# A change to a kernel

A Trainium2 kernel in Tile for eight cores. Each change is traced through the code before it is run; then its result is given, and at the end why.

## The inputs

From the reference program:

~~~python
kernel_name = 'mk_xattn_ffn_d1_seqx_r4_8832a4'
~~~

The reference program's inputs, by name, type and shape, before any split over the cores:

~~~text
x: bfloat16 [16, 128, 256]
ctx_1024: bfloat16 [16, 128, 256]
L0_xattn_w_q: bfloat16 [256, 256]
L0_xattn_b_q: bfloat16 [256]
L0_xattn_w_k: bfloat16 [256, 256]
L0_xattn_b_k: bfloat16 [256]
L0_xattn_w_v: bfloat16 [256, 256]
L0_xattn_b_v: bfloat16 [256]
L0_xattn_w_o: bfloat16 [256, 256]
L0_xattn_b_o: bfloat16 [256]
L0_ffn_W_fc: bfloat16 [1024, 256]
L0_ffn_W_proj: bfloat16 [256, 1024]
~~~

## The kernel

This version passes the check below.

~~~python
from contextlib import ExitStack
import concourse.tile as tile
from concourse import bass, mybir
from concourse.libnrt import (
    PhysicalAddress,
    get_dma_mask_from_physical,
    logical_to_physical_core_id,
)
CORES = 8
EPS = 1e-5
ALL = ("core_a", "core_b", "hbm")
def input_shard_spec():
    return {
        "x": (ALL, None, None), "ctx_1024": (ALL, None, None),
        "L0_ffn_W_fc": (ALL, None), "L0_ffn_W_proj": (None, ALL),
    }
def lif_thresholds(beta=0.9, steps=5):
    def count(y):
        mem, n = 0.0, 0
        for _ in range(steps):
            mem = beta * mem + y - (1.0 if mem > 1.0 else 0.0)
            n += mem > 1.0
        return n
    out = []
    for k in range(1, steps + 1):
        lo, hi = 0.0, 4.0
        for _ in range(80):
            mid = 0.5 * (lo + hi)
            lo, hi = (lo, mid) if count(mid) >= k else (mid, hi)
        out.append(lo)
    return out
def kernel(tc: tile.TileContext, ins: dict, outs: list) -> None:
    nc = tc.nc
    bf, f16, f32, i32 = mybir.dt.bfloat16, mybir.dt.float16, mybir.dt.float32, mybir.dt.int32
    Alu, Act = mybir.AluOpType, mybir.ActivationFunctionType
    P, D, H, F, NB = 128, 256, 16, 1024, 2
    S5 = 5.0
    out = outs[0]
    with (
        tc.sbuf_pool(name="const", bufs=1) as cp,
        tc.sbuf_pool(name="work", bufs=2) as wp,
        tc.psum_pool(name="psum", bufs=1) as ps,
    ):
        ring, taken = list(range(8)), [0]
        def bank(shape, dt=f32, at=None):
            if at is None:
                at = ring.pop(0)
                ring.append(at)
            taken[0] += 1
            return ps.tile(shape, dt, name=f"s{taken[0]}", offset=2048 * at)
        def vcopy(dst, src):
            nc.vector.tensor_copy(dst, src)
        def acopy(dst, src):
            nc.scalar.copy(dst, src)
        def mm(dst, lhsT, rhs, start=True, stop=True, **kw):
            nc.tensor.matmul(dst, lhsT=lhsT, rhs=rhs, start=start, stop=stop, **kw)
        with tc.manual_schedule(), ExitStack() as ctx_stack:
            def load(name, ap, shape):
                t = cp.tile(shape, bf, name=name)
                nc.sync.dma_start(out=t[:], in_=ap)
                return t
            def wload(n):
                return load(n, ins["L0_xattn_" + n][:, :].rearrange("(c p) d -> p c d", p=P), [P, 2, D])
            x = load("x_sb", ins["x"][:, :, :].rearrange("b s d -> s b d"), [P, NB, D])
            ctx = load("ctx_sb", ins["ctx_1024"][:, :, :].rearrange("b s d -> s b d"), [P, NB, D])
            wk, wq = wload("w_k"), wload("w_q")
            wfc = load("wfc", ins["L0_ffn_W_fc"][:, :], [P, 1, D])
            wpr = load("wpr", ins["L0_ffn_W_proj"][:, :].rearrange("(c p) f -> p c f", p=P), [P, 2, P])
            wv, wo = wload("w_v"), wload("w_o")
            bqk = cp.tile([P, D], bf, name="bqk")
            bv = cp.tile([P, D], bf, name="bv")
            bo = cp.tile([P, D], bf, name="bo")
            def bload(eng, t, i, n):
                eng.dma_start(out=t[i:i + 1, :], in_=ins["L0_xattn_" + n][:].unsqueeze(0))
            junk = cp.tile([P, D], bf, name="junk")
            nc.vector.memset(junk[:], 0.5)
            for t in (bqk, bv):
                nc.vector.memset(t[:].bitcast(mybir.dt.uint32), 0)
            ident = cp.tile([P, P], bf, name="ident")
            nc.gpsimd.memset(ident[:], 1.0)
            nc.gpsimd.affine_select(
                out=ident[:], in_=ident[:], pattern=[[1, P]], compare_op=Alu.is_equal,
                fill=0.0, base=0, channel_multiplier=-1,
            )
            pidx = cp.tile([P, 1], i32, name="pidx")
            nc.gpsimd.iota(pidx[:], pattern=[[0, 1]], base=0, channel_multiplier=1)
            bload(nc.gpsimd, bqk, 0, "b_k")
            bload(nc.gpsimd, bqk, 1, "b_q")
            bload(nc.gpsimd, bv, 0, "b_v")
            nc.gpsimd.dma_start(out=bo[:], in_=ins["L0_xattn_b_o"][:].unsqueeze(0).to_broadcast([P, D]))
            def warm(n, cols=D, at=None):
                wt = bank([P, D], at=at)
                for _ in range(n):
                    mm(wt[:, :cols], junk[:, :P], junk[:, :cols])
            warm(11)
            mhalf = cp.tile([P, 1], f32, name="mhalf")
            nc.vector.memset(mhalf[:], -0.5)
            V = cp.tile([P, NB, H + 2, 17], bf, name="V")
            nc.vector.memset(V[:, :, :, 16:17], 1.0)
            nc.vector.memset(V[:, :, H:, :], 1.0)
            pbit = cp.tile([P, 1], i32, name="pbit")
            nc.vector.tensor_scalar(pbit[:], pidx[:], 16, None, Alu.bitwise_and)
            mask = cp.tile([P, 2], f32, name="mask")
            nc.vector.tensor_scalar(mask[:, 1:2], pbit[:], 0.25 / 16, None, Alu.mult)
            nc.vector.tensor_scalar(mask[:, 0:1], mask[:, 1:2], -1.0, 0.25, Alu.mult, Alu.add)
            parity = cp.tile([P, 2], f32, name="parity")
            nc.vector.tensor_scalar(parity[:], mask[:], 4.0, None, Alu.mult)
            cen = cp.tile([P, 2, D], bf, name="cen")
            nc.vector.memset(cen[:], -1.0 / D)
            for c in range(2):
                nc.vector.tensor_scalar(cen[:, c, c * P:(c + 1) * P], ident[:], -1.0 / D, None, Alu.add)
            ident5 = cp.tile([P, P], bf, name="ident5")
            nc.vector.tensor_scalar(ident5[:], ident[:], S5, None, Alu.mult)
            wmine = cp.tile([P, 4, P], bf, name="wmine")
            wall = cp.tile([P, CORES, 4 * P], bf, name="wall")
            every = [cp.tile([P, CORES - 1, D], bf, name=f"every{b}") for b in range(NB)]
            cc = ctx_stack.enter_context(tc.collective(
                replica_groups=[list(range(CORES))], shared_outs=[t[:] for t in (wall, *every)], sems=1 + NB))
            stats = cp.tile([P, NB, 6], f32, name="stats")
            mv = cp.tile([P, NB, 2], f32, name="mv")
            rstd = cp.tile([P, NB], f32, name="rstd")
            xn = cp.tile([P, NB, D], bf, name="xn")
            xc = cp.tile([P, NB, D], bf, name="xc")
            for b in range(NB):
                nc.vector.bn_stats(stats[:, b, :], x[:, b, :])
                nc.vector.bn_aggr(mv[:, b, :], stats[:, b, :])
                nc.vector.tensor_scalar(rstd[:, b:b + 1], mv[:, b, 1:2], EPS, None, Alu.add)
                nc.gpsimd.tensor_tensor(rstd[:, b:b + 1], rstd[:, b:b + 1], mhalf[:], Alu.pow)
            def norm_apply(b):
                nc.vector.tensor_scalar(
                    xn[:, b, :], x[:, b, :], mv[:, b, 0:1], rstd[:, b:b + 1], Alu.subtract, Alu.mult
                )
            def transposed(dst, src, rs, cs, copy, at=None):
                pt = bank([P, len(cs), len(rs), P], bf, at)
                for i, c in enumerate(cs):
                    for j, r in enumerate(rs):
                        nc.tensor.transpose(pt[:, i, j, :], src[:, r, c * P:(c + 1) * P], ident[:])
                to = dst[:, cs[0]:cs[-1] + 1, rs[0] * P:(rs[-1] + 1) * P]
                if copy is None:
                    return lambda eng: eng(to, pt[:].rearrange("p c r q -> p c (r q)"))
                copy(to, pt[:].rearrange("p c r q -> p c (r q)"))
            def sq(name):
                return cp.tile([P, 2, D], bf, name=name)
            ctxT, xnT, wkT, wqT, wvT, woC = (
                sq(n) for n in ("ctxT", "xnT", "wkT", "wqT", "wvT", "woC"))
            K = cp.tile([P, 2, D], bf, name="K")
            Q = cp.tile([P, 2, 2, D], bf, name="Q")
            kept = {}
            def keep(name, b, shape, dt=bf):
                if (name, b) not in kept:
                    kept[name, b] = cp.tile(shape, dt, name=f"{name}{b}")
                return kept[name, b]
            def bsl(b):
                return slice(b * P, (b + 1) * P)
            def proj(pt, wT, actT, bias, b, c):
                mm(pt, bqk[:, c * P:(c + 1) * P], pick(bias), True, False)
                for k in range(2):
                    mm(pt, wT[:, k, c * P:(c + 1) * P], actT[:, k, bsl(b)], False, k == 1)
            def kproj(b, copy):
                kt = bank([P, 2, P])
                for c in range(2):
                    proj(kt[:, c, :], wkT, ctxT, 0, b, c)
                copy(K[:, :, bsl(b)], kt[:])
            def qproj(b, c, eng):
                qt = bank([P, P])
                proj(qt[:], wqT, xnT, 1, b, c)
                if eng == "v":
                    nc.vector.tensor_tensor(
                        Q[:, c, :, bsl(b)], qt[:].unsqueeze(1).to_broadcast([P, 2, P]),
                        mask[:].unsqueeze(2).to_broadcast([P, 2, P]), Alu.mult)
                else:
                    for i in range(2):
                        nc.scalar.mul(Q[:, c, i, bsl(b)], qt[:], mask[:, i:i + 1])
            def qproj_both(b):
                qt = bank([P, 2, P])
                for c in range(2):
                    proj(qt[:, c, :], wqT, xnT, 1, b, c)
                nc.vector.tensor_tensor(
                    Q[:, :, :, bsl(b)], qt[:].unsqueeze(2).to_broadcast([P, 2, 2, P]),
                    mask[:].unsqueeze(1).unsqueeze(3).to_broadcast([P, 2, 2, P]), Alu.mult)
            E = {}
            def scores(b, j):
                sc = bank([P, 2, 2, P])
                for c in range(2):
                    mm(sc[:, c, :, :], K[32 * j:32 * j + 32, c, bsl(b)], Q[32 * j:32 * j + 32, c, :, bsl(b)],
                       tile_position=(32 * j, 0))
                e = cp.tile([P, 2, 2, P], bf, name=f"e{b}{j}")
                nc.scalar.activation(e[:], sc[:], Act.Exp)
                E[b, j] = e
            def values():
                vt = bank([P, NB, D])
                for b in range(NB):
                    mm(vt[:, b, :], pick(0), bv[:], True, False)
                    for k in range(2):
                        mm(vt[:, b, :], ctxT[:, k, bsl(b)], wvT[:, k, :], False, k == 1)
                def scaled(b):
                    to, frm = V[:, b, 0:H, 0:16], vt[:, b, :].rearrange("p (h e) -> p h e", e=16)
                    if b:
                        nc.scalar.mul(to, frm, S5)
                    else:
                        nc.vector.tensor_scalar(to, frm, S5, None, Alu.mult)
                return scaled
            def pick(i):
                return ident[:, i:i + 1].to_broadcast([P, P])
            thetas = lif_thresholds()
            heads = cp.tile([P, 2, 8], bf, name="heads")
            for i, scale in enumerate((1.0 / 64, 1.0)):
                nc.gpsimd.memset(heads[:, i, :], scale)
            for base, step, sign in ((0, 16, -1), (15, 16, 1)):
                nc.gpsimd.affine_select(
                    out=heads[:], in_=heads[:], pattern=[[0, 2], [sign * step, 8]], compare_op=Alu.is_ge,
                    fill=0.0, base=base, channel_multiplier=-sign,
                )
            ones = cp.tile([P, 1], bf, name="ones")
            nc.gpsimd.memset(ones[:], 1.0)
            mean_w = cp.tile([P, 1], bf, name="mean_w")
            nc.gpsimd.memset(mean_w[:], 1.0 / D)
            transposed(ctxT, ctx, (0, 1), (0, 1), acopy)
            transposed(wkT, wk, (0, 1), (0, 1), acopy)
            norm_apply(0)
            transposed(wqT, wq, (0, 1), (0, 1), vcopy)
            transposed(xnT, xn, (0,), (0, 1), vcopy)
            norm_apply(1)
            kproj(0, acopy)
            bsum = cp.tile([P, 1], f32, name="bsum")
            mean = cp.tile([P, NB], f32, name="mean")
            xb = cp.tile([P, NB, D], f32, name="xb")
            nc.vector.reduce_sum(bsum[:], bo[:], axis=mybir.AxisListType.X)
            def add_bias(b):
                nc.gpsimd.tensor_tensor(xb[:, b, :], x[:, b, :], bo[:], Alu.add)
            def center(b):
                nc.gpsimd.tensor_tensor(
                    xc[:, b, :], xb[:, b, :], mean[:, b:b + 1].to_broadcast([P, D]), Alu.subtract)
            sqk = cp.tile([P, 2, D], bf, name="sqk")
            nc.gpsimd.tensor_tensor(sqk[:, :, bsl(0)], K[:, :, bsl(0)], K[:, :, bsl(0)], Alu.mult)
            nc.gpsimd.tensor_scalar(bsum[:], bsum[:], 1.0 / D, None, Alu.mult)
            nc.gpsimd.tensor_tensor(mean[:], mv[:, :, 0], bsum[:].to_broadcast([P, NB]), Alu.add)
            qproj(0, 0, "v")
            qproj(0, 1, "a")
            transposed(xnT, xn, (1,), (0, 1), vcopy)
            kproj(1, acopy)
            wmt = bank([P, 4, P], bf)
            for k in range(2):
                nc.tensor.transpose(wmt[:, k, :], wfc[:, 0, k * P:(k + 1) * P], ident[:])
                nc.tensor.transpose(wmt[:, 2 + k, :], wpr[:, k, :], ident[:])
            vcopy(wmine[:], wmt[:])
            transposed(wvT, wv, (0, 1), (0, 1), vcopy)
            inc = cc.remote_dma_broadcast_einops(
                wall[:], wmine[:].rearrange("p k f -> p (k f)"), remote_sem=cc.sems[0], repeat="R p f -> S p R f")
            cc.wait_inc(cc.sems[0], inc, acquire=[wall[:]])
            nc.gpsimd.tensor_tensor(sqk[:, :, bsl(1)], K[:, :, bsl(1)], K[:, :, bsl(1)], Alu.mult)
            for b in range(NB):
                add_bias(b)
                center(b)
            NORM_LIMIT = 8.0
            sqq0 = cp.tile([P, 2, 2, P], bf, name="sqq0")
            sqq1 = cp.tile([P, 2, P], bf, name="sqq1")
            nc.vector.tensor_tensor(sqq0[:], Q[:, :, :, bsl(0)], Q[:, :, :, bsl(0)], Alu.mult)
            for j in range(4):
                scores(0, j)
            qt = bank([P, 2, P])
            for c in range(2):
                proj(qt[:, c, :], wqT, xnT, 1, 1, c)
            q1 = cp.tile([P, 2, P], bf, name="q1")
            nc.vector.tensor_scalar(q1[:], qt[:], 0.25, None, Alu.mult)
            nc.vector.tensor_tensor(sqq1[:], q1[:], q1[:], Alu.mult)
            scale_values = values()
            scale_values(0)
            wct = bank([P, 2, D])
            def center_wo(k):
                for r in range(2):
                    mm(wct[:, k, :], wo[:, r, k * P:(k + 1) * P], cen[:, r, :], r == 0, r == 1)
            norms_ps = bank([P, 67])
            norms = norms_ps[:, :64].rearrange("p (a c b h) -> p a c b h", a=2, c=2, b=NB)
            def norms_k(b):
                for c in range(2):
                    mm(norms[:, 0, c, b, :], sqk[:, c, bsl(b)], heads[:, 0, :])
            norms_k(0)
            for c in range(2):
                for i in range(2):
                    mm(norms[:, 1, c, 0, :], sqq0[:, c, i, :], heads[:, 1, :], i == 0, i == 1)
            for k in range(2):
                for r in range(2):
                    mm(norms_ps[:, 64 + k:65 + k], wo[:, r, k * P:(k + 1) * P], mean_w[:], r == 0, r == 1)
            norms_k(1)
            for c in range(2):
                mm(norms[:, 1, c, 1, :], sqq1[:, c, :], heads[:, 1, :])
            center_wo(0)
            scale_values(1)
            within = cp.tile([P, 64], bf, name="within")
            counts = cp.tile([P, 1], bf, name="counts")
            count = cp.tile([1, 1], i32, name="count")
            wom = cp.tile([P, 2], bf, name="wom")
            nc.vector.tensor_scalar(
                within[:], norms_ps[:, :64], NORM_LIMIT, 0.0, Alu.is_le, Alu.add,
                accum_out=counts[:])
            for i in range(2):
                nc.vector.tensor_scalar(Q[:, :, i, bsl(1)], q1[:], parity[:, i:i + 1], None, Alu.mult)
            def safe_scores(b):
                for j in range(4):
                    sc = bank([P, 2, 2, P])
                    for c in range(2):
                        for i in range(2):
                            mm(sc[:, c, i, :], Q[32 * j:32 * j + 32, c, i, bsl(b)], K[32 * j:32 * j + 32, c, bsl(b)],
                               tile_position=(32 * j, 0))
                    top = wp.tile([P, 2, 2], f32, name="top")
                    nc.vector.reduce_max(top[:], sc[:], axis=mybir.AxisListType.X)
                    less = wp.tile([P, 2, 2, P], f32, name="less")
                    nc.vector.tensor_tensor(
                        less[:], sc[:], top[:].unsqueeze(3).to_broadcast([P, 2, 2, P]), Alu.subtract)
                    eb = wp.tile([P, 2, 2, P], bf, name="eb")
                    nc.scalar.activation(eb[:], less[:], Act.Exp)
                    et = bank([P, 2, 2, P], bf)
                    for c in range(2):
                        for i in range(2):
                            nc.tensor.transpose(et[:, c, i, :], eb[:, c, i, :], ident[:])
                    vcopy(E[b, j][:], et[:])
            fin = cp.tile([P, NB, D], bf, name="fin")
            atts, attTs, xcps, x2cs, x2s = {}, {}, {}, {}, {}
            rs, h2s, yss, inds, means = {}, {}, {}, {}, {}
            def weigh(b, half, at=None):
                at = bank([P, 2, 4, 3, 17], at=at)
                for jj in range(2):
                    j = 2 * half + jj
                    for c in range(2):
                        for i in range(2):
                            h = 8 * c + 2 * j + i
                            mm(at[:, c, 2 * jj + i], E[b, j][:, c, i, :], V[:, b, h:h + 3, :])
                return at[:, :, :, 0, :]
            def divide(b, half, at, between=lambda: None):
                att = atts[b] = keep("att", b, [P, 2, 2, 4, 16])
                rec = wp.tile([P, 2, 4], f32, name="rec")
                nc.vector.reciprocal(rec[:], at[:, :, :, 16])
                between()
                nc.vector.tensor_tensor(
                    att[:, :, half], at[:, :, :, 0:16], rec[:].unsqueeze(3).to_broadcast([P, 2, 4, 16]), Alu.mult)
            def attend(b, half, at=None):
                divide(b, half, weigh(b, half, at))
            def attend_T(b, copy):
                atp = bank([P, 2, P], bf)
                attf = atts[b][:].rearrange("p c n h e -> p (c n h e)")
                for k in range(2):
                    nc.tensor.transpose(atp[:, k, :], attf[:, k * P:(k + 1) * P], ident[:])
                attT = keep("attT", b, [P, 2, P])
                copy(attT[:], atp[:])
                attTs[b] = attT
            def center2_start(b):
                xcps[b] = [bank([P, P]) for _ in range(2)]
                for c in range(2):
                    cs = slice(c * P, (c + 1) * P)
                    mm(xcps[b][c][:], xc[:, b, cs], ident5[:], True, False)
            def center2(b, copies):
                x2c = wp.tile([P, 2, P], bf, name="x2c")
                for c in range(2):
                    for k in range(2):
                        mm(xcps[b][c][:], woC[:, k, c * P:(c + 1) * P], attTs[b][:, k, :], False, k == 1)
                    copies[c](x2c[:, c, :], xcps[b][c][:])
                x2cs[b] = x2c
            def variance(b):
                sqr = wp.tile([P, 2, P], bf, name="sqr")
                nc.gpsimd.tensor_tensor(sqr[:], x2cs[b][:], x2cs[b][:], Alu.mult)
                vb = bank([P, 2])
                for k in range(2):
                    mm(vb[:, 1:2], attTs[b][:, k, :], wom[:, k:k + 1], k == 0, k == 1)
                for c in range(2):
                    mm(vb[:, 0:1], sqr[:, c, :], mean_w[:], c == 0, c == 1)
                inv = wp.tile([P, 1], f32, name="inv")
                nc.vector.tensor_scalar(inv[:], vb[:, 0:1], EPS * S5 * S5, None, Alu.add)
                nc.vector.reciprocal(inv[:], inv[:])
                means[b] = wp.tile([P, 1], f32, name="mean2")
                nc.vector.tensor_scalar(means[b][:], vb[:, 1:2], 0.2, mean[:, b:b + 1], Alu.mult, Alu.add)
                return inv
            def residual(b, parts):
                for n in range(parts):
                    x2s[b, n] = bank([P, D // parts], at=X2[b] if n == 0 else ring.pop(0))
                    for c in range(n * 2 // parts, (n + 1) * 2 // parts):
                        lo = c * P - n * D // parts
                        mm(x2s[b, n][:, lo:lo + P], x2cs[b][:, c, :], ident[:], lo == 0, False)
            hidden_units = ((0, 3), (3, 6), (6, 8))
            def hidden(b, n, eng):
                lo, hi = hidden_units[n]
                if n == 0:
                    rs[b] = wp.tile([P, 8, P], bf, name="r")
                    h2s[b] = wp.tile([P, 8, P], bf, name="h2")
                hp = bank([P, hi - lo, P])
                for f in range(lo, hi):
                    for k in range(2):
                        mm(hp[:, f - lo, :], wall[:, f, k * P:(k + 1) * P], x2cs[b][:, k, :], k == 0, k == 1)
                if eng == "v":
                    nc.vector.tensor_scalar(rs[b][:, lo:hi, :], hp[:], 0.0, None, Alu.max)
                else:
                    nc.scalar.activation(rs[b][:, lo:hi, :], hp[:], Act.Relu)
            def square(b, n):
                lo, hi = hidden_units[n]
                nc.vector.tensor_tensor(h2s[b][:, lo:hi, :], rs[b][:, lo:hi, :], rs[b][:, lo:hi, :], Alu.mult)
            def drive(b, n, parts):
                lo, hi = n * D // parts, (n + 1) * D // parts
                y = bank([P, hi - lo])
                for f in range(8):
                    mm(y[:], h2s[b][:, f, :], wall[:, f, 2 * P + lo:2 * P + hi], f == 0, f == 7)
                yss[b, n] = y, lo, hi
            def drive_out(b, n, inv, eng):
                ps_y, lo, hi = yss[b, n]
                yss[b, n] = y = wp.tile([P, hi - lo], f16, name=f"y{b}{n}")
                if eng == "v":
                    nc.vector.tensor_scalar(y[:], ps_y[:], inv[:], None, Alu.mult)
                else:
                    nc.scalar.activation(y[:], ps_y[:], Act.Copy, scale=inv[:])
                inds[b, n] = wp.tile([P, 5, hi - lo], bf, name=f"ind{b}{n}"), lo, hi
            def spikes(b, n):
                for k, th in enumerate(lif_thresholds()):
                    nc.vector.tensor_scalar(inds[b, n][0][:, k, :], yss[b, n][:], th, None, Alu.is_gt)
            def add_spikes(b, n):
                ind, lo, hi = inds[b, n]
                for k in range(5):
                    mm(x2s[b, n][:], ident[:], ind[:, k, :], False, k == 4)
            def finish(b, n):
                _, lo, hi = inds[b, n]
                nc.vector.scalar_tensor_tensor(
                    fin[:, b, lo:hi], x2s[b, n][:], 0.2, means[b][:].to_broadcast([P, hi - lo]), Alu.mult, Alu.add)
            first = weigh(0, 0)
            mm(norms_ps[:1, 66:], counts[:], ones[:])
            center_wo(1)
            acopy(woC[:], wct[:])
            second = weigh(0, 1)
            vcopy(count[:], norms_ps[:1, 66:])
            divide(0, 0, first)
            divide(0, 1, second)
            for j in range(4):
                scores(1, j)
            vcopy(wom[:], norms_ps[:, 64:66])
            X2 = ring[1], ring[0]
            del ring[:2]
            engines = [mybir.EngineType.PE, mybir.EngineType.Activation, mybir.EngineType.DVE]
            n_within = nc.values_load(count[:], engines=engines)
            with tc.If(n_within != 64 * P, preferred_fallthrough_block=False):
                for b in range(NB):
                    safe_scores(b)
                attend(0, 0)
                attend(0, 1)
            attend_T(0, vcopy)
            center2_start(0)
            warm(3, at=X2[1])
            center2(0, (vcopy, acopy))
            attend(1, 0, X2[0])
            attend(1, 1)
            hidden(0, 0, "a")
            hidden(0, 1, "a")
            attend_T(1, vcopy)
            hidden(0, 2, "a")
            center2_start(1)
            square(0, 0)
            square(0, 1)
            center2(1, (acopy, acopy))
            square(0, 2)
            residual(0, 1)
            t0 = variance(0)
            drive(0, 0, 1)
            drive_out(0, 0, t0, "a")
            spikes(0, 0)
            hidden(1, 0, "a")
            hidden(1, 1, "a")
            hidden(1, 2, "a")
            for n in range(3):
                square(1, n)
            residual(1, 2)
            t1 = variance(1)
            add_spikes(0, 0)
            finish(0, 0)
            drive(1, 0, 2)
            drive_out(1, 0, t1, "a")
            spikes(1, 0)
            drive(1, 1, 2)
            drive_out(1, 1, t1, "a")
            spikes(1, 1)
            add_spikes(1, 0)
            add_spikes(1, 1)
            finish(1, 0)
            finish(1, 1)
            dst = out[:, :, :].rearrange("(r b) s d -> s b r d", b=NB)
            for arm in tc.SwitchCoreId([mybir.EngineType.Pool, mybir.EngineType.SP], n=128):
                rank = arm.logical % CORES
                node = arm.logical - rank
                to = PhysicalAddress.from_phys(logical_to_physical_core_id(node))
                if rank == 0:
                    cc.wait_entry_barrier(synchronizes=[e[:] for e in every])
                    total = 0
                    for r in range(1, CORES):
                        frm = logical_to_physical_core_id(node + r)
                        total += bin(get_dma_mask_from_physical(frm, to.phys)).count("1")
                for b in range(NB):
                    if rank:
                        cc.remote_dma(
                            every[b][:, rank - 1, :], fin[:, b, :], remote_sem=cc.sems[1 + b],
                            pid=to.pnc, routing_id=to.rid,
                            dma_engine_mask=get_dma_mask_from_physical(arm.pa.phys, to.phys),
                        )
                    else:
                        nc.sync.dma_start(out=dst[:, b, 0, :], in_=fin[:, b, :])
                        cc.wait_inc(cc.sems[1 + b], total, acquire=[every[b][:]])
                        nc.sync.dma_start(out=dst[:, b, 1:, :], in_=every[b][:])
~~~

## The check

Each version is built for the chip and then run in the instruction-level simulator with its race detector on. The run must end, and the outputs must be finite and agree with the reference within bounds. A version can fail by a data race, a semaphore race, a deadlock, NaN or inf, wrong values, a read of memory that it has not written, or a refusal by the build. The simulator fills memory that was never written with NaN and refuses most reads of bytes that still belong to an earlier tile. Tile gives a tile its slot at its first write; tiles of one tag take their slots in the order in which the code first writes them, while other ready work may be reordered; a deadlock over slots is found when the kernel is built.

## Change 1, to the kernel above

~~~diff
--- before.py
+++ after.py
@@ -195,10 +195,7 @@
                         mm(vt[:, b, :], ctxT[:, k, bsl(b)], wvT[:, k, :], False, k == 1)
                 def scaled(b):
                     to, frm = V[:, b, 0:H, 0:16], vt[:, b, :].rearrange("p (h e) -> p h e", e=16)
-                    if b:
-                        nc.scalar.mul(to, frm, S5)
-                    else:
-                        nc.vector.tensor_scalar(to, frm, S5, None, Alu.mult)
+                    nc.vector.tensor_scalar(to, frm, S5, None, Alu.mult)
                 return scaled
             def pick(i):
                 return ident[:, i:i + 1].to_broadcast([P, P])
@@ -286,7 +283,6 @@
             for c in range(2):
                 mm(norms[:, 1, c, 1, :], sqq1[:, c, :], heads[:, 1, :])
             center_wo(0)
-            scale_values(1)
             within = cp.tile([P, 64], bf, name="within")
             counts = cp.tile([P, 1], bf, name="counts")
             count = cp.tile([1, 1], i32, name="count")
@@ -426,11 +422,13 @@
             vcopy(count[:], norms_ps[:1, 66:])
             divide(0, 0, first)
             divide(0, 1, second)
+            ring[:] = ring[:3] + [ring[6], ring[4], ring[5], ring[7], ring[3]]
             for j in range(4):
                 scores(1, j)
             vcopy(wom[:], norms_ps[:, 64:66])
             X2 = ring[1], ring[0]
-            del ring[:2]
+            after = ring[2:3] + ring[4:] + ring[3:4]
+            ring[:] = after[:-1]
             engines = [mybir.EngineType.PE, mybir.EngineType.Activation, mybir.EngineType.DVE]
             n_within = nc.values_load(count[:], engines=engines)
             with tc.If(n_within != 64 * P, preferred_fallthrough_block=False):
@@ -438,10 +436,12 @@
                     safe_scores(b)
                 attend(0, 0)
                 attend(0, 1)
+            ring[:] = after
             attend_T(0, vcopy)
+            scale_values(1)
             center2_start(0)
             warm(3, at=X2[1])
-            center2(0, (vcopy, acopy))
+            center2(0, (vcopy, vcopy))
             attend(1, 0, X2[0])
             attend(1, 1)
             hidden(0, 0, "a")
~~~

### Trace

1. The hunks in order.
 - `scaled(b)`: the b=1 write of `V[:, 1, 0:16, 0:16]` from `vt` moves from ScalarE to VectorE.
 - `scale_values(1)` is removed after `center_wo(0)`.
 - `ring` is permuted before `scores(1, j)`.
 - `del ring[:2]` becomes `after`, with one bank left out of `ring` for the If.
 - After the If, `ring[:] = after`, and `scale_values(1)` is issued behind `attend_T(0, vcopy)`.
 - `center2(0, ...)` copies its second half on VectorE.

2. The ring position at the permutation has to be counted. Calls of `bank` without `at`: warm 0, ctxT 1, wkT 2, wqT 3, xnT 4, kproj 5, qproj 6 and 7, xnT 0, kproj(1) 1, wmt 2, wvT 3, scores(0) 4 to 7, `qt` 0, `vt` 1, `wct` 2, `norms_ps` 3, `first` 4, `second` 5. That leaves `ring` = [6,7,0,1,2,3,4,5]. So `vt` sits in bank 1, which the old order gave to the fourth `scores(1, j)`.

3. Does the later read of `vt` meet a reused bank 1? The permutation gives [6,7,0] + [4,2,3,5,1] = [6,7,0,4,2,3,5,1]. The four scores take 6, 7, 0, 4, and bank 1 is untouched. `ring` is then [2,3,5,1,6,7,0,4].

4. Bank 4 for `scores(1, 3)` held `first`. Its readers are the reciprocal and multiply of `divide(0, 0, first)`, written before the scores, so Tile has a release to wait on that lies earlier in program order. Banks 6, 7 and 0 held scores(0) tiles and `qt`; Exp and the `q1` op read those earlier still. No cycle arises.

5. `X2 = ring[1], ring[0]` is (3, 2), the same pair as before. `after` = [5] + [6,7,0,4] + [1] = [5,6,7,0,4,1]: six distinct banks, without 2 and 3. Inside the If, `after[:-1]` is [5,6,7,0,4].

6. Can the If body overwrite `vt`? `safe_scores` takes two banks per j, 16 over both b, and the two `attend` calls take two more: 18 pops over five banks, never bank 1. In `safe_scores` at most an `sc` and an `et` are live together, so five suffice there. The old six-bank ring came back to its start after 18 pops; five would end rotated by three, but `ring[:] = after` resets it. Bank 5 first replaces `second`, which `divide(0, 1, second)` has read.

7. Is `V[:, 1]` read before its delayed write? `weigh(0, ...)` reads `V[:, b, h:h + 3, :]` with b=0 only, also inside the If; h=15 reaches index 17 of 18. The first b=1 reads are in `attend(1, 0, X2[0])`, after `scale_values(1)`. Column 16 and heads 16 and 17 come from the early memsets. The write is complete in time through Tile's dependency.

8. Banks after the If: `attend_T(0)` 5, `center2_start(0)` 6 and 7, warm 2, `attend(1, 0)` 3, `attend(1, 1)` 0, `hidden(0, 0)` 4, `hidden(0, 1)` 1. That last one is the first reuse of `vt`'s bank, and the VectorE read precedes it in the code. Bank 2's `wct` was read by `acopy(woC[:], wct[:])`; bank 3's `norms_ps` was last read for `wom`.

9. Onward: `attend_T(1)` 5, `hidden(0, 2)` 6, `center2_start(1)` 7 and 0, residual(0) 3, `variance(0)` 4, `drive(0, 0)` 1, hidden(1) 5, 6, 7. Bank 0 held the attend(1,1) output, which its divide consumed; 6 and 7 held `xcps[0]`, consumed by `center2(0)`. `residual(1, 2)` takes 2, then pops 0 for good, after `center2(1)` has read it. Remaining [4,1,5,6,7]: `variance(1)` 4, drives 1 and 5. Bank 4's `vb` was read for `inv` and `means`; bank 1's `y` by `drive_out(0, ...)`. The long-lived accumulators in 3, 2 and 0 are left alone.

10. Does the open accumulation in `xcps[0]` lose its written bits? Its groups start in banks 6 and 7, and no matmul enters either until `center2(0)` ends them; the warm is in 2. The Trainium skill on PSUM limits a first matmul's clear to its own bank.

11. New operands: VectorE reading fp32 PSUM and writing bf16 SBUF is legal by the skill's PSUM access table, with a single PSUM input. `x2c[:, 1, :]` gets the same value from VectorE. Multiplying by 5.0 gives the same result up to rounding.

12. No fault is found. The riskiest access is the VectorE read of `vt` in bank 1 after the If; `ring[:] = after[:-1]` together with the permutation keeps that bank free until `hidden(0, 1)`. A pass is expected.

Verdict before the run: it passes the check (chance of passing: 92 in 100).

### Result

The version passed the check.

## Why change 1 passed

A near version deadlocked:

~~~text
concourse.bass_interp.DeadlockException: Deadlock detected!
Tile s32_455 (needed by I-409, BassTileConditionalBlock from kernel.py::433) is waiting for a slot of tag 'offset=2048 bytes=2048 bufs=1 align_bytes=32' of pool 'psum' (bufs=1); all of that tag's slots are held by s18_319.
If the tiles on a line above must be live at the same time, raise bufs= for their tag or give some of them another tag.
If tiles on the same bytes must be live at the same time, give one of them other bytes, for example with offset= or a larger ring window.
[cut]
~~~

From that version to this one:

~~~diff
--- before.py
+++ after.py
@@ -428,5 +428,6 @@
             vcopy(wom[:], norms_ps[:, 64:66])
             X2 = ring[1], ring[0]
-            ring[:] = ring[2:3] + ring[4:] + ring[3:4]
+            after = ring[2:3] + ring[4:] + ring[3:4]
+            ring[:] = after[:-1]
             engines = [mybir.EngineType.PE, mybir.EngineType.Activation, mybir.EngineType.DVE]
             n_within = nc.values_load(count[:], engines=engines)
@@ -436,4 +437,5 @@
                 attend(0, 0)
                 attend(0, 1)
+            ring[:] = after
             attend_T(0, vcopy)
             scale_values(1)
~~~

The likeliest break was bank 1 inside the If. The eighteenth pop puts `vt`, also the eighteenth tile made by `bank`, in bank 1. Its last reader, `scale_values(1)`, now stands behind the If. The permutation sends `scores(1, j)` to banks 6, 7, 0 and 4, so bank 1 stays out of their way, and `after` is [5,6,7,0,4,1].

The near version gave the If all six. Its sixth pop, the `et` of j=2 for b=0, is the thirty-second tile and falls on bank 1. The message says the same: `s32_455`, needed by `BassTileConditionalBlock`, waits for `offset=2048`, held by `s18_319`. Tile schedules an If as one unit, so it cannot start until bank 1 is free, while the read that frees bank 1 comes after it. That rule comes from the language's description; the message shows the wait.

`ring[:] = after[:-1]` leaves [5,6,7,0,4] for the 18 pops inside, and `ring[:] = after` gives bank 1 back. Its next tile is that of `hidden(0, 1)`, after the read of `vt`. In the kernel before the change, `scale_values(1)` stood ahead of `scores(1, j)`, so bank 1 was already free. Whether the If body executed is not shown, and nothing ran on a chip.

The trace in hindsight. The forecast was right. Step 6 decided it: 16 pops in `safe_scores` and two in `attend` go over five banks, "never bank 1". Recounted, 18 pops over five banks end rotated by three, and six return to the start, as it says. Steps 2, 3 and 5 supply the order behind it, and steps 8 and 9 recount correctly to [4,1,5,6,7].



The result settles that no slot cycle is left at build time and that the late write of `V[:, 1]` is in time in the simulator. It does not show the body of the If executing. No step rested on left-out lines.

To carry over. When, inside `tc.manual_schedule()`, a PSUM tile's last read is moved behind a `tc.If`, count every bank taken inside the block, and check that the tile's own bank is not among them, since Tile schedules the block as one unit and the written order keeps the read behind it.
